# A change to a kernel

A Trainium2 kernel in raw Bass for eight cores. Each change is traced through the code before it is run; then its result is given, and at the end why.

## The inputs

From the reference program:

~~~python
kernel_name = 'mk_prb_d2_jaxref_r8_24f289'
~~~

The reference program's inputs, by name, type and shape, before any split over the cores:

~~~text
L0_attn_x: float32 [16, 512, 128]
L0_attn_Q: float32 [64, 128, 16]
L0_attn_K: float32 [64, 128, 16]
L0_attn_V: float32 [64, 128, 16]
L0_attn_W: float32 [128, 64, 16]
L0_ffn_w_gate: int32 [384, 128]
L0_ffn_w_up: int32 [384, 128]
L0_ffn_w_down: int32 [128, 384]
L1_attn_Wq: float32 [128, 128]
L1_attn_Wv: float32 [128, 128]
L1_attn_Wo: float32 [128, 128]
L1_attn_bo: float32 [128]
L1_ffn_router_w: float32 [8, 128]
L1_ffn_w_gate: float32 [8, 256, 128]
L1_ffn_w_up: float32 [8, 256, 128]
L1_ffn_w_down: float32 [8, 128, 256]
~~~

## The kernel

This version passes the check below. Parts that the changes do not touch are left out, as marked.

~~~python
from contextlib import ExitStack
import numpy as np
import concourse.bass as bass
from concourse import mybir
F32 = mybir.dt.float32
F16 = mybir.dt.float16
BF16 = mybir.dt.bfloat16
I32 = mybir.dt.int32
ALU = mybir.AluOpType
ACT = mybir.ActivationFunctionType
AX_X = mybir.AxisListType.X
P = 128
CORES = 8
ALL_BATCH, SEQ, D = 16, 512, 128
BATCH = ALL_BATCH // CORES
# ... lines 16 to 19 left out
NPAIR = H // 2
UNITS = BATCH * NPAIR
# ... lines 22 to 62 left out
def wait(eng, sem, value):
    if value > 0:
        eng.wait_ge(sem, value)
# ... lines 66 to 124 left out
def program(nc, c):
# ... lines 126 to 129 left out
    with nc.Block() as block:
        @block.sync
        def _(sp):
            w.load_first(sp)
            for u in range(UNITS):
# ... lines 135 to 138 left out
        def _(pe):
# ... lines 140 to 147 left out
            pe.wait_ge(at0.exp_done, 3 * 2 * UNITS)
            ffn.tensor_gate_up(pe, 0, 0)
            w.wait_constants(pe)
            pe.wait_ge(at0.pT_copied, 3 * 2 * UNITS)
# ... lines 152 to 158 left out
            at1.tensor_maxima(pe, 6, at1.AHEAD)
            at1.tensor(pe)
            experts.tensor_gate_up(pe, 0, 0)
            at1.turn_sums(pe, "after", at1.LAST - 1)
            at1.tensor_last_values(pe)
            experts.tensor_gate_up(pe, 0, 1)
            at1.turn_sums(pe, "after", at1.LAST)
            for u in expert_units:
                if u > 0:
                    for k in range(NFH):
                        experts.tensor_gate_up(pe, u, k)
                        if u == 1 and k == 0:
                            at1.turn_mixed(pe, "after")
                    if u == 1:
                        at1.project_out(pe, "after")
                    experts.tensor_down(pe, u - 1)
            experts.tensor_down_last(pe, expert_units[-1])
        @block.scalar
        def _(act):
            w.load_quarter(act, 0)
            w.high_half(act)
            norm0.first_high(act)
            at0.scalar_first(act)
            at0.scalar_units(act)
            at0.copy_values(act, at0.last)
            beside.scalar(act, UNITS - 1, 1)
            at0.scalar_turn_last(act)
            ffn.scalar_tanh(act, 0, 0)
            ffn.scalar_tanh(act, 0, 1)
            ffn.scalar_tanh(act, 0, 2)
            at0.y_high(act, at0.last)
            at1.scalar(act)
            at1.copy_y(act, at1.LAST - 1)
            experts.scalar_silu(act, 0, 0)
            at1.copy_y(act, at1.LAST)
            experts.scalar_silu(act, 0, 1)
            for u in expert_units:
                if u > 0:
                    for k in range(NFH):
                        experts.scalar_silu(act, u, k)
                        if u == 1 and k == 0:
                            at1.scalar_last_out(act)
                for k in range(NFH):
                    experts.scalar_high(act, u, k)
        @block.vector
        def _(dve):
            norm0.statistics(dve, 0, w.x_landed, 16)
            norm0.normalise(dve, 0)
            w.low_half(dve)
            norm0.first_low(dve)
            at0.vector_first(dve)
            at0.vector_units(dve)
            at0.add(dve, at0.last - 1)
            at1.vector_maxima(dve, range(0, 4))
            ffn.vector_multiply(dve, 0, 0)
            at1.vector_maxima(dve, range(4, 6))
            ffn.vector_multiply(dve, 0, 1)
            ffn.vector_multiply(dve, 0, 2)
            at0.y_low(dve, at0.last)
            at1.vector_maxima(dve, range(6, at1.AHEAD))
            at1.vector(dve)
            at1.take_sums(dve, "after", at1.LAST - 1)
            experts.vector_multiply(dve, 0, 0)
            at1.take_sums(dve, "after", at1.LAST)
            experts.vector_multiply(dve, 0, 1)
            for u in expert_units:
                if u > 0:
                    for k in range(NFH):
                        experts.vector_multiply(dve, u, k)
                    if u == expert_units[-1]:
                        for k in range(NFH):
                            experts.low(dve, u, k)
                    if u == 1:
                        at1.add(dve, "after", BATCH - 1)
                    experts.vector_mix(dve, u - 1, at1.spare_emptied, x_added)
            experts.vector_mix(dve, BATCH * E - 1, at1.spare_emptied, x_added)
        @block.gpsimd
        def _(pool):
            w.constants(pool)
            at1.clear(pool)
# ... lines 239 to 245 stand in the diff
                ffn.gpsimd_gate(pool, 0, k)
            for k in range(NHID):
                ffn.gpsimd_high(pool, 0, k)
                ffn.low(pool, 0, k)
            at1.gpsimd(pool)
            for u in expert_units[:-1]:
                for k in range(NFH):
                    experts.low(pool, u, k)
def gpsimd_behind(pool, c, g):
    w, norm0, norm1, beside, at1 = c.weights, c.norm0, c.norm1, c.beside, c.attention1
    if g == 0:
        w.split(pool, 2, 3)
        w.high(pool, 3)
    elif g == 1:
        w.low(pool, 3)
        w.high(pool, 4)
    elif g == 2:
        w.low(pool, 4)
        w.high(pool, 5)
    elif g == 3:
        w.low(pool, 5)
        w.scale_ffn(pool)
    elif g == 4:
        norm0.normalise(pool, 1, range(0, 3))
    elif g == 5:
        norm0.normalise(pool, 1, range(3, NB))
        w.high(pool, 6)
    elif g == 6:
        w.low(pool, 6)
        w.high(pool, 7)
    elif g == 7:
        w.low(pool, 7)
        w.split(pool, 8, 10)
    elif g == 8:
        w.split_piece(pool, 0)
        w.piece_high(pool, 1)
    elif g == 9:
        w.piece_low(pool, 1)
        w.split_piece(pool, 2)
    elif g in (10, 12, 14):
        k = (g - 10) // 2
        beside.raise_gate(pool, k)
        w.piece_high(pool, 3 + k)
    elif g in (11, 13, 15):
        k = (g - 11) // 2
        beside.split_hidden(pool, k)
        w.piece_low(pool, 3 + k)
    elif g == 16:
        w.split_piece(pool, 6)
        w.piece_high(pool, 7)
    elif g == 17:
        w.piece_low(pool, 7)
        w.split_piece(pool, 8)
    elif g == 18:
        w.split_piece(pool, 9)
        w.piece_high(pool, 10)
    elif g == 19:
        w.piece_low(pool, 10)
        w.split_piece(pool, 11)
    elif g == 21:
        norm1.newton(pool, 0)
    elif g == 22:
        norm1.normalise(pool, 0, range(0, 3))
    elif g == 23:
        norm1.normalise(pool, 0, range(3, NB))
    elif g == 24:
        w.wait_constants(pool)
        at1.add_bias(pool, 0, range(0, 2))
    elif g == 25:
        at1.add_bias(pool, 0, range(2, NB))
    elif g == 26:
        pool.wait_ge(at1.cleared, 2)
        pool.wait_ge(beside.queries_taken, 1)
        at1.turn_parts(pool, 0, H, at1.rotating, 0)
    elif g == 27:
        at1.add_parts(pool, 0, H, at1.rotating, 0)
    elif g == 28:
        at1.take_rest(pool, 0, H, at1.rotating, 0, at1.rotated_ready)
    elif g == 29:
        at1.copy_strip(pool, 0, 0, NG - 1)
    elif g == 30:
        at1.copy_strip(pool, 0, NG - 1, 1)
class Weights:
    QUARTER = H // 4 * 2 * DQ
    def __init__(self, nc, c, ctx, layer0):
        def sb(name, shape, dt=F32):
            return layer0.enter_context(nc.sbuf_tensor(f"loaded_{name}", shape, dt))
        def sem(name):
            return ctx.enter_context(nc.semaphore(f"w_{name}"))
# ... lines 335 to 340 left out
        self.x_landed = [sem(f"x_landed{t}") for t in range(NT - NB + 1)]
        self.loaded = {n: sem(f"{n}_loaded") for n in ("qk0", "qk1", "qk2", "qk3", "v", "w", "ffn", "layer1", "moe0", "moe1",
                                                       "moe2", "moe3", "moe_down0", "moe_down1",
                                                       "constants")}
        self.hi_done, self.first_split = sem("hi_done"), sem("first_split")
        self.pool_hi, self.pool_scaled, self.split_done = sem("pool_hi"), sem("pool_scaled"), sem("split_done")
        self.piece_made, self.piece_split = sem("piece_made"), sem("piece_split")
        self.ident_ready = sem("ident_ready")
# ... lines 349 to 466 left out
class Norm:
    NEWTON = 3
    ROOT = 4 + 1
    def __init__(self, nc, c, ctx, name, banks, newton=3):
        def sb(n, shape):
            return ctx.enter_context(nc.sbuf_tensor(f"{name}_{n}", shape, F32))
        def sem(n):
            return ctx.enter_context(nc.semaphore(f"{name}_{n}"))
# ... lines 475 to 481 left out
        self.chain, self.normed_ready, self.turned, self.hi_done, self.lo_done, self.first_turned, self.first_hi = map(
            sem, ("chain", "normed_ready", "turned", "hi_done", "lo_done", "first_turned", "first_hi"))
# ... lines 484 to 538 left out
    def normalise(self, eng, b, tiles=range(NB)):
        c = self.c
        means, _, rstd, _, _ = self.of(b)
        eng.wait_ge(self.chain, self.steps * (b + 1))
        for t in tiles:
            eng.tensor_scalar(self.normed[b][:, t, :], c.x[:, b * NB + t, :], means[:, t:t + 1],
                                   rstd[:, t:t + 1], ALU.subtract, ALU.mult).then_inc(self.normed_ready, 1)
    def halves(self):
        half = SEQ // 2
        return [(slice(n * half, (n + 1) * half), self.half_bank[n][:, 0:half]) for n in range(2)]
    def first_turn(self, pe):
        for t in range(NB):
            n, at = divmod(t, NB // 2)
            pe.wait_ge(self.normed_ready, t + 1)
            mm = pe.transpose(self.half_bank[n][:, at * P:(at + 1) * P], self.normed[0][:, t, :], self.c.ident[:, :])
            if t == NB // 2 - 1:
                mm.then_inc(self.first_turned, 1)
        mm.then_inc(self.turned, 1)
    def first_high(self, act):
        (first, first_bank), (second, second_bank) = self.halves()
        act.wait_ge(self.first_turned, 1)
        act.activation(self.c.xT[0][:, first], first_bank, ACT.Copy).then_inc(self.first_hi, 1)
        act.wait_ge(self.turned, 1)
        act.activation(self.c.xT[0][:, second], second_bank, ACT.Copy).then_inc(self.hi_done, 1)
    def first_low(self, dve):
        (first, first_bank), (second, second_bank) = self.halves()
        dve.wait_ge(self.first_hi, 1)
        dve.tensor_tensor(self.c.xT[1][:, first], first_bank, self.c.xT[0][:, first], ALU.subtract)
        dve.wait_ge(self.hi_done, 1)
        dve.tensor_tensor(self.c.xT[1][:, second], second_bank, self.c.xT[0][:, second], ALU.subtract
                          ).then_inc(self.lo_done, 1)
    def turn(self, pe, b):
        pe.wait_ge(self.normed_ready, NB * (b + 1))
        for t in range(NB):
            mm = pe.transpose(self.bank[b][:, t * P:(t + 1) * P], self.normed[b][:, t, :], self.c.ident[:, :])
        return mm
    def high_half(self, act, b, turned, count):
        act.wait_ge(turned, count)
        act.activation(self.c.xT[0][:, b * SEQ:(b + 1) * SEQ], self.bank[b], ACT.Copy).then_inc(self.hi_done, 1)
    def low_half(self, dve, b, done):
        at = slice(b * SEQ, (b + 1) * SEQ)
        dve.wait_ge(self.hi_done, b + 1)
        dve.tensor_tensor(self.c.xT[1][:, at], self.bank[b], self.c.xT[0][:, at], ALU.subtract).then_inc(done, 1)
class Unit:
    def __init__(self, number):
        self.number, self.batch, self.pair = number, number // NPAIR, number % NPAIR
    def __add__(self, n):
        return Unit(self.number + n)
    def __sub__(self, n):
        return Unit(self.number - n)
def exists(unit):
    return 0 <= unit.number < UNITS
class Attention0:
    SHARE = ((3,), (2, 0), (1,))
    TURNS = (((0, 0),), ((1, 0), (3, 3 * P)), ((2, 0),))
    MOVES = 4
    def __init__(self, nc, c, ctx, memory):
        def sb(n, shape, dt=F32):
            return memory.enter_context(nc.sbuf_tensor(f"at0_{n}", shape, dt))
        def sem(n):
            return ctx.enter_context(nc.semaphore(f"at0_{n}"))
        self.c = c
        self.first, self.last = Unit(0), Unit(UNITS - 1)
        self.halves = [sb(f"halves{j}", [P, 2, SEQ], F16) for j in range(2)]
        self.query = [sb(f"query{j}", [P, SEQ], F16) for j in range(2)]
        self.key = [sb(f"key{j}", [P, 2, SEQ], F16) for j in range(2)]
        self.prob = [[sb(f"prob{j}_{i}", [P, (i + 1) * P]) for i in range(NB)] for j in range(2)]
        self.probT = [[sb(f"probT{j}_{k}", [P, SEQ - k * P]) for k in range(NB)] for j in range(2)]
        self.neg_max, self.total, self.inv_total = (
            [sb(f"{n}{j}", [P, NB]) for j in range(2)] for n in ("neg_max", "total", "inv_total"))
        self.val = sb("val", [P, NB, 2 * DQ])
        self.yT = [sb(f"yT_{n}", [P, SEQ], F16) for n in ("hi", "lo")]
        self.first_bank = [[c.banks(n)[0:DQ, :] for n in pair] for pair in ((0, 6), (7, 5))]
        self.mix_bank = c.banks(1)
        s_bank = [c.banks(2 + n) for n in range(3)]
        self.pT_bank = [c.banks(5 + n) for n in range(3)]
        self.place = {3: s_bank[0][:, 0:4 * P], 2: s_bank[1][:, 0:3 * P], 0: s_bank[1][:, 3 * P:4 * P],
                      1: s_bank[2][:, 0:2 * P]}
        self.qk_ready, self.val_ready, self.s_ready, self.pT_ready, self.y_ready, self.z_ready = map(
            sem, ("qk_ready", "val_ready", "s_ready", "pT_ready", "y_ready", "z_ready"))
        self.hi_done, self.exp_done, self.pT_copied, self.val_copied, self.y_hi_done = map(
            sem, ("hi_done", "exp_done", "pT_copied", "val_copied", "y_hi_done"))
        self.max_done, self.lo_done, self.sums_inverted, self.prob_ready, self.y_lo_done, self.z_added = map(
            sem, ("max_done", "lo_done", "sums_inverted", "prob_ready", "y_lo_done", "z_added"))
        self.first_ready, self.first_hi, self.first_lo = map(sem, ("first_ready", "first_hi", "first_lo"))
        self.moved = [sem(f"moved{j}") for j in range(2)]
    def qk_bank(self, unit, j):
        g = 2 * unit.number + j
        return self.c.banks(1 if g == 2 else 0)
    def xT(self, n, unit, at, size):
        first = unit.batch * SEQ + at
        return self.c.xT[n][:, first:first + size]
    def project_qk(self, pe, unit, j):
        c, head = self.c, 2 * unit.pair + j
        u = unit.number
        g = 2 * u + j
        if unit.pair == 0 and j == 0:
            pe.wait_ge(c.norm0.lo_done, unit.batch + 1)
        if unit.batch == 0 and head % 4 == 0:
            if head == 0:
                pe.wait_ge(c.weights.first_split, 1)
            else:
                c.weights.wait_split(pe, f"qk{head // 4}")
        if u == 0:
            for bank, rows in zip(self.first_bank[j], (slice(0, DQ), slice(DQ, P))):
                for n, (a, b) in enumerate(HALVES):
                    mm = pe.matmul(bank, c.QK[a][:, head, rows], self.xT(b, unit, 0, SEQ), start=n == 0, stop=n == 2)
                mm.then_inc(self.first_ready, 1)
            return
        if g >= 4:
            pe.wait_ge(self.lo_done, g - 2)
        for n, (a, b) in enumerate(HALVES):
            mm = pe.matmul(self.qk_bank(unit, j), c.QK[a][:, head, :], self.xT(b, unit, 0, SEQ),
                           start=n == 0, stop=n == 2)
        mm.then_inc(self.qk_ready, 1)
    def project_values(self, pe, unit):
        c, u = self.c, unit.number
        if u == 0:
            c.weights.wait_split(pe, "v")
            pe.wait_ge(self.lo_done, 1)
        wait(pe, self.y_lo_done, u)
        for t in range(NB):
            for n, (a, b) in enumerate(HALVES):
                mm = pe.matmul(self.mix_bank[:, t * P:(t + 1) * P], self.xT(a, unit, t * P, P),
                               c.VT[b][:, unit.pair * 2 * DQ:(unit.pair + 1) * 2 * DQ], start=n == 0, stop=n == 2)
        mm.then_inc(self.val_ready, 1)
    def scores(self, pe, unit, j):
        u = unit.number
        g = 2 * u + j
        if u == 0:
            pe.wait_ge(self.first_lo, 2 * j + 2)
            (q_hi, q_lo), (k_hi, k_lo) = (self.first_halves(2 * j + n) for n in range(2))
            products = [(q_hi, k_hi), (q_hi, k_lo), (q_lo, k_hi)]
        else:
            pe.wait_ge(self.moved[j], 16 * self.MOVES * u)
            products = [(self.query[j], self.key[j][:, n]) for n in range(2)]
        for k, blocks in enumerate(self.SHARE):
            wait(pe, self.exp_done, 3 * (g - 1) + k + 1)
            for i in blocks:
                for n, (query, key) in enumerate(products):
                    mm = pe.matmul(self.place[i], query[:, i * P:(i + 1) * P], key[:, 0:(i + 1) * P],
                                   start=n == 0, stop=n == len(products) - 1)
            mm.then_inc(self.s_ready, 1)
    def turn(self, pe, unit, j, k):
        g = 2 * unit.number + j
        bank, keys = self.pT_bank[k], self.TURNS[k]
        pe.wait_ge(self.prob_ready, g + 1)
        wait(pe, self.pT_copied, 3 * (g - 1) + k + 1)
        if bank is self.pT_bank[2]:
            self.c.beside.wait_left(pe, (unit.number, j))
        for kb, at in keys:
            for i in range(kb, NB):
                mm = pe.transpose(bank[:, at + (i - kb) * P:at + (i - kb + 1) * P],
                                  self.prob[j][i][:, kb * P:(kb + 1) * P], self.c.ident[:, :])
        mm.then_inc(self.pT_ready, 1)
    def weigh_values(self, pe, unit):
        u = unit.number
        pe.wait_ge(self.pT_copied, 6 * u + 6)
        pe.wait_ge(self.val_copied, u + 1)
        wait(pe, self.z_added, u)
        for kb in range(NB):
            for j in range(2):
                mm = pe.matmul(self.mix_bank[j * DQ:(j + 1) * DQ, kb * P:SEQ], self.val[:, kb, j * DQ:(j + 1) * DQ],
                               self.probT[j][kb][:, :], start=kb == 0, stop=kb == NB - 1)
        mm.then_inc(self.y_ready, 1)
    def project_out(self, pe, unit):
        c, u = self.c, unit.number
        if u == 0:
            c.weights.wait_split(pe, "w")
        pe.wait_ge(self.y_lo_done, u + 1)
        pe.wait_ge(self.val_copied, min(u + 2, UNITS))
        for t in range(NB):
            for n, (a, w) in enumerate(HALVES):
                mm = pe.matmul(self.mix_bank[:, t * P:(t + 1) * P], self.yT[a][:, t * P:(t + 1) * P],
                               c.W[w][:, unit.pair, :], start=n == 0, stop=n == 2)
        mm.then_inc(self.z_ready, 1)
    def tensor_first(self, pe):
        self.project_qk(pe, self.first, 0)
        self.project_qk(pe, self.first, 1)
    def tensor_units(self, pe):
        for u in range(UNITS):
            unit = Unit(u)
            self.scores(pe, unit, 0)
            if u == 0:
                self.project_qk(pe, self.first + 1, 0)
            if exists(unit - 2):
                self.project_out(pe, unit - 2)
            if exists(unit - 1):
                for k in range(len(self.TURNS)):
                    self.turn(pe, unit - 1, 1, k)
            if exists(unit + 1):
                self.project_qk(pe, unit + 1, 1)
            self.scores(pe, unit, 1)
            self.c.beside.tensor(pe, u, 0)
            if exists(unit - 1):
                self.weigh_values(pe, unit - 1)
            else:
                self.project_values(pe, unit)
            for k in range(len(self.TURNS)):
                self.turn(pe, unit, 0, k)
            if exists(unit + 2):
                self.project_qk(pe, unit + 2, 0)
            if exists(unit - 1):
                self.project_values(pe, unit)
            self.c.beside.tensor(pe, u, 1)
    def tensor_turn_last(self, pe):
        for k in range(len(self.TURNS)):
            self.turn(pe, self.last, 1, k)
    def first_halves(self, n):
        j, is_key = divmod(n, 2)
        query, key, halves = self.query[j][0:DQ, :], self.key[j][0:DQ, :, :], self.halves[j][0:DQ, :, :]
        return (key[:, 0], key[:, 1]) if is_key else (query, halves[:, 1])
    def first_high(self, act, n):
        act.wait_ge(self.first_ready, n + 1)
        act.activation(self.first_halves(n)[0], self.first_bank[n // 2][n % 2], ACT.Copy, scale=QK_SCALE
                       ).then_inc(self.first_hi, 1)
    def qk_high(self, act, unit, j):
        u = unit.number
        act.wait_ge(self.qk_ready, 2 * u + j - 1)
        wait(act, self.moved[j], 16 * self.MOVES * (u - 1))
        act.activation(self.halves[j][:, 0, :], self.qk_bank(unit, j), ACT.Copy, scale=QK_SCALE
                       ).then_inc(self.hi_done, 1)
    def exponentials(self, act, unit, j, k):
        g = 2 * unit.number + j
        wait(act, self.pT_ready, 3 * (g - 1))
        act.wait_ge(self.max_done, 3 * g + k + 1)
        for i in self.SHARE[k]:
            op = act.activation(self.prob[j][i][:, :], self.place[i], ACT.Exp, bias=self.neg_max[j][:, i:i + 1],
                                scale=-1.0, accum_out=self.total[j][:, i:i + 1])
        op.then_inc(self.exp_done, 1)
    def copy_turned(self, act, unit, j, k):
        u = unit.number
        bank, keys = self.pT_bank[k], self.TURNS[k]
        wait(act, self.y_ready, u)
        act.wait_ge(self.pT_ready, 3 * (2 * u + j) + k + 1)
        for kb, at in keys:
            op = act.activation(self.probT[j][kb][:, :], bank[:, at:at + SEQ - kb * P], ACT.Copy)
        op.then_inc(self.pT_copied, 1)
    def y_high(self, act, unit):
        u = unit.number
        act.wait_ge(self.y_ready, u + 1)
        wait(act, self.z_ready, u)
        act.activation(self.yT[0][:, :], self.mix_bank, ACT.Copy).then_inc(self.y_hi_done, 1)
    def copy_values(self, act, unit):
        u = unit.number
        act.wait_ge(self.val_ready, u + 1)
        wait(act, self.y_ready, u)
        act.activation(self.val[:, :, :].rearrange("p t d -> p (t d)"), self.mix_bank, ACT.Copy
                       ).then_inc(self.val_copied, 1)
    def scalar_first(self, act):
        for n in range(4):
            self.first_high(act, n)
    def scalar_units(self, act):
        for u in range(UNITS):
            unit = Unit(u)
            if exists(unit - 1):
                self.copy_values(act, unit - 1)
                self.c.beside.scalar(act, u - 1, 1)
            for k in range(len(self.SHARE)):
                self.exponentials(act, unit, 0, k)
                if u == 0 and k == 0:
                    self.qk_high(act, self.first + 1, 0)
            if exists(unit - 1):
                for k in range(len(self.TURNS)):
                    self.copy_turned(act, unit - 1, 1, k)
            if exists(unit + 1):
                self.qk_high(act, unit + 1, 1)
            self.c.beside.scalar(act, u, 0)
            for k in range(len(self.SHARE)):
                self.exponentials(act, unit, 1, k)
            if exists(unit - 1):
                self.y_high(act, unit - 1)
            for k in range(len(self.TURNS)):
                self.copy_turned(act, unit, 0, k)
            if exists(unit + 2):
                self.qk_high(act, unit + 2, 0)
    def scalar_turn_last(self, act):
        for k in range(len(self.TURNS)):
            self.copy_turned(act, self.last, 1, k)
    def first_low(self, dve, n):
        hi, lo = self.first_halves(n)
        dve.wait_ge(self.first_hi, n + 1)
        dve.scalar_tensor_tensor(out=lo, in0=self.first_bank[n // 2][n % 2], scalar=QK_SCALE, in1=hi, op0=ALU.mult,
                                 op1=ALU.subtract).then_inc(self.first_lo, 1)
    def qk_low(self, dve, unit, j):
        dve.wait_ge(self.hi_done, 2 * unit.number + j - 1)
        dve.scalar_tensor_tensor(out=self.halves[j][:, 1, :], in0=self.qk_bank(unit, j), scalar=QK_SCALE,
                                 in1=self.halves[j][:, 0, :], op0=ALU.mult, op1=ALU.subtract
                                 ).then_inc(self.lo_done, 1)
    def maxima(self, dve, unit, j):
        g = 2 * unit.number + j
        if g == 0:
            dve.wait_ge(self.c.weights.ident_ready, 4)
        for k, blocks in enumerate(self.SHARE):
            dve.wait_ge(self.s_ready, 3 * g + k + 1)
            for i in blocks:
                mask = self.c.causal[:, SEQ - (i + 1) * P:SEQ]
                op = dve.tensor_tensor_reduce(out=self.place[i], in0=self.place[i], in1=mask, scale=-1.0, scalar=-MASKED,
                                              op0=ALU.add, op1=ALU.min, accum_out=self.neg_max[j][:, i:i + 1])
            op.then_inc(self.max_done, 1)
    def invert(self, dve, unit, j):
        g = 2 * unit.number + j
        dve.wait_ge(self.exp_done, 3 * (g + 1))
        dve.reciprocal(self.inv_total[j][:, :], self.total[j][:, :]).then_inc(self.sums_inverted, 1)
    def normalise(self, eng, g):
        j = g % 2
        eng.wait_ge(self.sums_inverted, g + 1)
        for i in range(NB):
            prob = self.prob[j][i][:, :]
            op = eng.tensor_scalar(prob, prob, self.inv_total[j][:, i:i + 1], 1.0, ALU.mult, ALU.mult)
        op.then_inc(self.prob_ready, 1)
    def y_low(self, dve, unit):
        dve.wait_ge(self.y_hi_done, unit.number + 1)
        dve.tensor_tensor(self.yT[1][:, :], self.mix_bank, self.yT[0][:, :], ALU.subtract).then_inc(self.y_lo_done, 1)
    def add(self, dve, unit):
        u = unit.number
        dve.wait_ge(self.z_ready, u + 1)
        wait(dve, self.z_added, u)
        x = self.c.x[:, unit.batch * NB:(unit.batch + 1) * NB, :]
        dve.scalar_tensor_tensor(out=x, in0=self.mix_bank.rearrange("p (t d) -> p t d", d=D), scalar=OUT_SCALE,
                                 in1=x, op0=ALU.mult, op1=ALU.add).then_inc(self.z_added, 1)
    def vector_first(self, dve):
        for n in range(4):
            self.first_low(dve, n)
    def vector_units(self, dve):
        for u in range(UNITS):
            unit = Unit(u)
            self.maxima(dve, unit, 0)
            if exists(unit + 1):
                self.qk_low(dve, unit + 1, 0)
            if exists(unit - 2):
                self.add(dve, unit - 2)
            self.c.beside.vector(dve, u, 0)
            self.invert(dve, unit, 0)
            if u == 0:
                self.normalise(dve, 0)
            self.c.beside.vector(dve, u, 1)
            self.maxima(dve, unit, 1)
            self.c.beside.vector(dve, u, 2)
            if exists(unit + 1):
# ... lines 879 to 884 stand in the diff
    def move(self, sp, u):
        for j in range(2 if u else 0):
            sp.wait_ge(self.lo_done, 2 * u + j - 1)
            wait(sp, self.s_ready, 3 * (2 * u + j - 1))
            q, k = self.halves[j][0:DQ, :, :], self.halves[j][DQ:P, :, :]
            for n in range(2):
                rows = slice(n * DQ, (n + 1) * DQ)
                sp.dma_start(self.query[j][rows, :], q[:, n, :]).then_inc(self.moved[j], 16)
                sp.dma_start(self.key[j][rows, :, :], k).then_inc(self.moved[j], 16)
class Gated:
    def __init__(self, nc, c, ctx, name, n_experts, weights, down, n_hid, gate, up, out, last_out=(),
                 first_batch=0):
        def sem(n):
            return ctx.enter_context(nc.semaphore(f"{name}_{n}"))
        self.c, self.n_experts, self.weights, self.down, self.n_hid = c, n_experts, weights, down, n_hid
        self.gate, self.up, self.out = ([c.banks(n) for n in banks] for banks in (gate, up, out))
        self.last_out = [c.banks(n) for n in last_out]
        self.first_batch = first_batch
        self.gate_ready, self.up_ready, self.gated_done, self.product_done, self.hi_done, self.lo_done = map(
            sem, ("gate_ready", "up_ready", "gated_done", "product_done", "hi_done", "lo_done"))
        self.out_ready, self.added, self.stored = map(sem, ("out_ready", "added", "stored"))
        self.gate_taken, self.curve_raised = map(sem, ("gate_taken", "curve_raised"))
    def tensor_gate_up(self, pe, u, k):
        c, b, e = self.c, self.first_batch + u // self.n_experts, u % self.n_experts
        x = [c.xT[n][:, b * SEQ:(b + 1) * SEQ] for n in range(2)]
        for m, (bank, ready, emptied) in enumerate(((self.gate[k], self.gate_ready, self.gated_done),
                                                    (self.up[k], self.up_ready, self.product_done))):
            wait(pe, emptied, self.n_hid * (u - 1) + k + 1)
            for n, (w, a) in enumerate(HALVES):
                mm = pe.matmul(bank, self.weights[w][:, e, m, k * P:(k + 1) * P], x[a], start=n == 0, stop=n == 2)
            mm.then_inc(ready, 1)
    def tensor_down(self, pe, u, tiles=range(NB)):
        e, j, out = u % self.n_experts, u % 2, self.out[u % len(self.out)]
        pe.wait_ge(self.lo_done, self.n_hid * (u + 1))
        wait(pe, self.added, u - 1)
        for t in tiles:
            for k in range(self.n_hid):
                for n, (a, w) in enumerate(HALVES):
                    mm = pe.matmul(out[:, t * P:(t + 1) * P], self.c.hidden[j][k][a][:, t * P:(t + 1) * P],
                                   self.down[w][:, e, k, :], start=k == 0 and n == 0,
                                   stop=k == self.n_hid - 1 and n == 2)
        if t == NB - 1:
            mm.then_inc(self.out_ready, 1)
    def tensor_down_last(self, pe, u):
        e, j = u % self.n_experts, u % 2
        wait(pe, self.added, u - 1)
        for k in range(self.n_hid):
            pe.wait_ge(self.lo_done, self.n_hid * u + k + 1)
            for t in range(NB):
                for n, (a, w) in enumerate(HALVES):
                    mm = pe.matmul(self.last_out[t][:, 0:P], self.c.hidden[j][k][a][:, t * P:(t + 1) * P],
                                   self.down[w][:, e, k, :], start=k == 0 and n == 0,
                                   stop=k == self.n_hid - 1 and n == 2)
        mm.then_inc(self.out_ready, 1)
    def scalar_silu(self, act, u, k):
        act.wait_ge(self.gate_ready, self.n_hid * u + k + 1)
        wait(act, self.product_done, self.n_hid * (u - 1) + k + 1)
        act.activation(self.c.act_gate[k][:, :], self.gate[k], ACT.Silu).then_inc(self.gated_done, 1)
    def scalar_tanh(self, act, u, k):
        act.wait_ge(self.gate_ready, self.n_hid * u + k + 1)
        act.activation(self.c.act_gate[k][:, :], self.gate[k], ACT.Tanh, scale=0.5)
        act.activation(self.c.product[k][:, :], self.gate[k], ACT.Copy, scale=0.5).then_inc(self.gate_taken, 1)
    def gpsimd_gate(self, pool, u, k):
        curve, half_gate = self.c.act_gate[k][:, :], self.c.product[k][:, :]
        pool.wait_ge(self.gate_taken, self.n_hid * u + k + 1)
        pool.tensor_scalar(curve, curve, 1.0, 1.0, ALU.add, ALU.mult).then_inc(self.curve_raised, 1)
        pool.wait_ge(self.curve_raised, self.n_hid * u + k + 1)
        pool.tensor_tensor(curve, half_gate, curve, ALU.mult).then_inc(self.gated_done, 1)
    def scalar_high(self, act, u, k):
        act.wait_ge(self.product_done, self.n_hid * u + k + 1)
        wait(act, self.out_ready, u - 1)
        act.activation(self.c.hidden[u % 2][k][0][:, :], self.c.product[k][:, :], ACT.Copy).then_inc(self.hi_done, 1)
    def gpsimd_high(self, pool, u, k):
        pool.wait_ge(self.product_done, self.n_hid * u + k + 1)
        pool.tensor_scalar(self.c.hidden[u % 2][k][0][:, :], self.c.product[k][:, :], 1.0, 1.0, ALU.mult, ALU.mult
                           ).then_inc(self.hi_done, 1)
    def low(self, eng, u, k):
        hi, lo = self.c.hidden[u % 2][k]
        eng.wait_ge(self.hi_done, self.n_hid * u + k + 1)
        eng.tensor_tensor(lo[:, :], self.c.product[k][:, :], hi[:, :], ALU.subtract).then_inc(self.lo_done, 1)
# ... lines 965 to 995 left out
class Beside:
# ... lines 997 to 1002 left out
    def __init__(self, nc, c, ctx):
        def sem(n):
            return ctx.enter_context(nc.semaphore(f"beside_{n}"))
# ... lines 1006 to 1009 left out
        self.gate_ready, self.gate_taken, self.curve_raised, self.gated_ready = map(
            sem, ("gate_ready", "gate_taken", "curve_raised", "gated_ready"))
        self.up_ready, self.product_ready, self.hi_done, self.lo_done, self.out_ready, self.added = map(
            sem, ("up_ready", "product_ready", "hi_done", "lo_done", "out_ready", "added"))
        self.queries_ready, self.queries_taken, self.packed_turned, self.queries_turned = map(
            sem, ("queries_ready", "queries_taken", "packed_turned", "queries_turned"))
# ... lines 1016 to 1120 left out
class Routing:
    PER_CHOICE = 13
    STEPS = 2 * PER_CHOICE + 1
    def __init__(self, nc, c, ctx, bank):
        def sb(n, shape):
            return ctx.enter_context(nc.sbuf_tensor(f"route_{n}", shape, F32))
        def sem(n):
            return ctx.enter_context(nc.semaphore(f"route_{n}"))
# ... lines 1129 to 1132 left out
        self.chain, self.gap_ready, self.gate_ready = map(sem, ("chain", "gap_ready", "gate_ready"))
# ... lines 1134 to 1196 left out
class Attention1:
# ... lines 1198 to 1210 left out
    def __init__(self, nc, c, ctx):
        def sb(n, shape, dt=F32):
            return ctx.enter_context(nc.sbuf_tensor(f"at1_{n}", shape, dt))
        def sem(n):
            return ctx.enter_context(nc.semaphore(f"at1_{n}"))
# ... lines 1216 to 1230 left out
        self.max_scored, self.scored, self.y_ready, self.spare_filled = map(
            sem, ("max_scored", "scored", "y_ready", "spare_filled"))
        self.max_done, self.max_hi_done, self.max_packed, self.y_copied, self.exp_done, self.spare_emptied = map(
            sem, ("max_done", "max_hi_done", "max_packed", "y_copied", "exp_done", "spare_emptied"))
        self.cleared, self.rotating, self.rotated_ready = map(
            sem, ("cleared", "rotating", "rotated_ready"))
        self.strips_copied, self.values_ready, self.inverted, self.bias_added = map(
            sem, ("strips_copied", "values_ready", "inverted", "bias_added"))
# ... lines 1239 to 1419 left out
    def down(self, pe, group, s, t):
        if (group, s) == self.DOWN:
            pe.wait_ge(self.c.attention0.z_added, UNITS)
# ... lines 1423 to 1540 left out
    def vector(self, dve):
        for group in range(GROUPS):
            b, g = divmod(group, NG)
            for s in range(GH):
# ... lines 1545 to 1549 left out
                if (group, s) == self.NORM:
                    self.c.ffn0.vector_add(dve, 0, self.c.attention0.z_added, UNITS)
# ... lines 1552 to 1614 left out
    def gpsimd(self, pool):
        c = self.c
        c.norm1.newton(pool, 1)
        c.norm1.normalise(pool, 1)
# ... lines 1619 to 1656 left out
~~~

## The check

Each version is built for the chip and then run in the instruction-level simulator with its race detector on. The run must end, and the outputs must be finite and agree with the reference within bounds. A version can fail by a data race, a semaphore race, a deadlock, NaN or inf, wrong values, a read of memory that it has not written, or a refusal by the build. The simulator fills memory that was never written with NaN and refuses most reads of bytes that still belong to an earlier tile.

## Change 1, to the kernel above

~~~diff
--- before.py
+++ after.py
@@ -239,7 +239,7 @@
             pool.wait_ge(norm0.lo_done, 1)
             w.split(pool, 0, 2)
             for g in range(2 * UNITS):
-                if g > 0:
+                if 0 < g < 2 * UNITS - 1:
                     at0.normalise(pool, g)
                 gpsimd_behind(pool, c, g)
             for k in range(NHID):
@@ -879,6 +879,8 @@
                 self.qk_low(dve, unit + 1, 1)
             self.c.beside.vector(dve, u, 3)
             self.invert(dve, unit, 1)
+            if unit.number == UNITS - 1:
+                self.normalise(dve, 2 * UNITS - 1)
             if exists(unit - 1):
                 self.y_low(dve, unit - 1)
             self.c.beside.vector(dve, u, 4)
~~~

### Trace

1. Hunk one: the Pool loop no longer calls `at0.normalise` for g = 2*UNITS-1. It touches `prob[1]`, `inv_total[1]`, `sums_inverted` and `prob_ready`. Hunk two: in `vector_units`, at the last unit, DVE runs `self.normalise(dve, 2*UNITS-1)` between `invert(unit, 1)` and `y_low(unit-1)`, on the same buffers and semaphores.

2. Sizes. The definition of H is left out, but `head // 4` selects qk0..qk3, which gives H = 16, NPAIR = 8, UNITS = 16. So g runs 0..31. Before: DVE g = 0, Pool g = 1..31. After: DVE g = 0 and 31, Pool g = 1..30. Each g adds one to `prob_ready`, total 32 either way, so no wait on it starves.

3. Legality of the new instructions. `eng.tensor_scalar(prob, prob, self.inv_total[j][:, i:i+1], 1.0, ...)` is fp32 in SBUF; DVE already runs it for g = 0. Operands start at partition 0. Legal, and it adds no space.

4. Does DVE read `inv_total[1]` fresh? `eng.wait_ge(self.sums_inverted, g + 1)` asks for 32, and the reciprocal just issued by `invert` carries the 32nd increment. It closes on that wait. The `prob[1]` bytes were written by `exponentials(15,1,k)`, and `invert` waited for `exp_done` >= 96. Also ordered. The earlier readers of `prob[1]`, turns of g = 29, are ordered by the `pT_ready` >= 90 wait before the exponentials of g = 31.

5. Can the new DVE position deadlock? Its only wait is met by the instruction before it. `y_low(14)` follows and waits for `y_hi_done`, which ACT gives after `exponentials(15,1)`, independent of it. PE's last turns wait for `prob_ready` >= 32, now from DVE. No cycle.

6. Does Pool lose an ordering it used? After g = 31 it goes to `ffn.gpsimd_gate`, which waits `gate_taken`; ACT raises that in `scalar_tanh`, after `scalar_turn_last`. That needs `pT_ready` 96, hence g = 31 normalised. Closed.

7. Now two engines count on `prob_ready` near the end. PE waits: `turn(15,0,k)` has g = 30 and needs `pe.wait_ge(self.prob_ready, 31)`. The intended increments are DVE g = 0 and Pool 1..30. Question: can DVE's g = 31 increment arrive before Pool's g = 30 one?
   At the first handover, g = 0 to 1: Pool's g = 1 waits `sums_inverted` >= 2, which DVE issues after `normalise(dve, 0)` on its strict FIFO. That one is ordered.

8. The chain behind DVE g = 31: `sums_inverted` 32 <- `exp_done` 96 <- ACT `exponentials(15,1,k)`. These wait `pT_ready` >= 3*30 = 90 (turns through g = 29) and `max_done` 94..96. Maxima wait `s_ready` 94..96 <- PE `scores(15,1)`, which waits `exp_done` 91..93 and `moved[1]`. In `tensor_units`, `scores(unit, 1)` precedes `turn(unit, 0, k)`. On ACT, `copy_turned(unit, 0, k)` follows the exponentials of j = 1. So nothing printed in this chain passes through `turn(15,0)` or Pool's g = 30. `prob_ready` >= 30 is all it implies, by turns of g = 29.

9. Could buffer reuse supply the order? g = 30 uses `prob[0]`, g = 31 uses `prob[1]`, so no. Contrast `experts.low`, also split between Pool and DVE: both engines share `product[k]` across units there; the body of `vector_multiply` is left out.
   Could `beside.vector(15, 2)` or `(15, 3)` supply it? Those bodies are left out. A wait on `beside.tensor(15,1)` is excluded: that sits behind `project_values(15)`, which needs `y_lo_done` 15 from the later `y_low(14)`. Pool's work at g = 30 is `copy_strip`, for attention 1, and its work at g = 29 comes before normalise 30. No printed line orders them.

10. Consequence: with 30 counted, the 31st can be Pool's g = 30 or DVE's g = 31. If Pool lags, PE transposes `prob[0]` blocks while Pool is still scaling them. The schedule probably has Pool first, since g = 30 is ready a whole score, maximum and exponential phase earlier, so values may come out right, yet the wait of 31 can be met by different increments.

11. Weighing: space, legality, deadlock and the new accesses of `prob[1]` close. The fault is `prob_ready`, incremented by DVE for g = 31 with no order against Pool's g = 30 or PE's wait for 31. The forecast is a semaphore race, with a data race on `prob[0]` as its follow-on.

Verdict before the run: it fails with a semaphore race (chance of passing: 10 in 100).

### Result

The version failed with a semaphore race.

~~~text
SemaphoreRace: DVE (I-5820) increments semaphore 178:at0_prob_ready from 31 to 32 and is not ordered after PE (I-2053)'s wait for it >= 31, which can be met by Pool (I-6852) (incremented it to 31) and also by this update: on hardware the wait may pass after either.
~~~

## Trying a fix

Steps 7 to 11 found it: DVE (I-5820) is g = 31, Pool (I-6852) is g = 30, and PE (I-2053) is `turn(15, 0, k)`. The repair tried here orders DVE's increment after Pool's; waiting for `prob_ready` >= 31 on DVE does so without delaying other engines' code.

~~~diff
--- before.py
+++ after.py
@@ -881,4 +881,5 @@
             self.invert(dve, unit, 1)
             if unit.number == UNITS - 1:
+                dve.wait_ge(self.prob_ready, 2 * UNITS - 1)
                 self.normalise(dve, 2 * UNITS - 1)
             if exists(unit - 1):
~~~

Without DVE's last increment only g = 0 to 30 can make 31, so DVE's increment now follows all that PE's wait counts. The new risk is a deadlock. `exp_done` 96 already implies the turns of g = 29, so Pool has only its left-out `copy_strip` before g = 30, which likely needs nothing later from DVE; `sums_inverted` 31 is already issued. No total changes. Chance of passing: 90 in 100.

The patched version passed the check.

The run confirms that DVE's increment now follows Pool's and that the run ends; the patched version was not run on a chip. This cures the fault and keeps g = 31 on DVE. It gives up the overlap of DVE's g = 31 with Pool's g = 30. "Without delaying other engines' code" is false: PE's `turn(15, 1, k)` waits for DVE. A wait before the `i = NB - 1` instruction would suffice. The forecast guessed at `copy_strip`.

## Why change 1 failed

The rule is this: a wait for at least a count is safe from an increment that it does not count if that increment is ordered after the wait, or after the increments that the wait counted; here DVE's increment for g = 31 was ordered after neither, and like each of the others it adds one, so it could stand in for Pool's. In the original kernel one Pool queue issued the increments for g = 1..31 in order, behind DVE's g = 0.

A chip could be harmed. The engines run independently and synchronise only through semaphores, as the Trainium skill's architecture page says, so a late Pool lets PE transpose `prob[0]` blocks not yet scaled. How often Pool would be that late was not run.

The trace in hindsight. Step 8 decided it, by following DVE's g = 31 back through `sums_inverted` and `exp_done` without meeting Pool's g = 30; step 7 had put the question. Step 2 inferred H = 16 from `head // 4`; the message's "from 31 to 32" bears out the total of 32. Step 9 left open whether the left-out `beside.vector` bodies order the two engines, and the failed run settles that they do not. Step 10's guess that Pool comes first held in the simulated run; it was not measured on a chip. The follow-on data race on `prob[0]` that step 11 names was not reported. The patched version rules it out, since DVE raises `prob_ready` for g = 31 only after Pool has finished g = 30.

To carry over. When one call among many that raise a shared counting semaphore moves to another engine, check for each earlier threshold whether the moved increment can arrive before the increment that the wait was meant for. A total that still adds up does not show this.
